# A change to a kernel

A Trainium2 kernel in Tile for eight cores. Each change is traced through the code before it is run; then its result is given, and at the end why.

## The inputs

From the reference program:

~~~python
kernel_name = 'mk_decoder_postln_d1_seqx_r8_066f24'
~~~

The reference program's inputs, by name, type and shape, before any split over the cores:

~~~text
x: bfloat16 [4, 256, 256]
ctx_512: bfloat16 [4, 256, 64]
L0_attn_w_qkv: bfloat16 [768, 256]
L0_attn_b_qkv: bfloat16 [768]
L0_attn_w_out: bfloat16 [256, 256]
L0_attn_b_out: bfloat16 [256]
L0_xattn_W0: bfloat16 [8, 64, 32]
L0_xattn_a_self0: bfloat16 [8, 32]
L0_xattn_a_neigh0: bfloat16 [8, 32]
L0_xattn_b0: bfloat16 [8, 32]
L0_xattn_W1: bfloat16 [8, 256, 32]
L0_xattn_a_self1: bfloat16 [8, 32]
L0_xattn_a_neigh1: bfloat16 [8, 32]
L0_xattn_b1: bfloat16 [8, 32]
L0_ffn_gate_w: bfloat16 [16, 256]
L0_ffn_expert_gate_w: bfloat16 [16, 176, 256]
L0_ffn_expert_up_w: bfloat16 [16, 176, 256]
L0_ffn_expert_down_w: bfloat16 [16, 256, 176]
L0_ffn_shared_gate_w: bfloat16 [704, 256]
L0_ffn_shared_up_w: bfloat16 [704, 256]
L0_ffn_shared_down_w: bfloat16 [256, 704]
L0_ffn_shared_expert_gate_w: bfloat16 [1, 256]
~~~

## The kernel

This version passes the check below. Parts that the changes do not touch are left out, as marked.

~~~python
import numpy as np, ml_dtypes
from concourse import mybir, bass
from concourse.libnrt import PhysicalAddress, logical_to_physical_core_id, get_dma_mask_from_physical
BF = mybir.dt.bfloat16
F32 = mybir.dt.float32
ALU = mybir.AluOpType
ACT = mybir.ActivationFunctionType
AX = mybir.AxisListType
NEG = -1.0e30
def input_shard_spec():
    b = ("core_a", "core_b")
    c = ("core_a", "core_b", "hbm")
# ... lines 13 to 27 left out
def tables():
    bf = ml_dtypes.bfloat16
    ident = np.eye(128, dtype=np.float32)
    P = np.arange(128)
    dcol = 0.2 * ((P % 32)[:, None] == np.arange(8)[None]).astype(np.float32)
    ctab = np.concatenate([ident, dcol], 1).astype(np.float32).astype(bf)
    freq = 10000.0 ** (-(np.arange(16) // 2) / 8.0)
    cs = lambda pos: (np.cos(pos[:, None] * freq[None]), np.sin(pos[:, None] * freq[None]))
    (c0, s0), (c1, s1) = cs(P), cs(P + 128)
    dg = [((P % 32) == gg + 2 * (P // 32)).astype(np.float32)[:, None] for gg in range(2)]
    e8 = ((P % 32) == 8).astype(np.float32)[:, None]
    ctf = np.concatenate([c0, c1, s0, s1] + dg + [e8], 1).astype(np.float32)
    pt, pf = [], []
# ... lines 41 to 47 left out
    crow = np.concatenate([((P % 32) == gg + 2 * (P // 32)) for gg in range(2)] + [(P % 32) == 8])[None].astype(np.float32).astype(bf)
    return ctab, ctf, crow, np.stack(pt).astype(np.float32).astype(bf), np.stack(pf).astype(np.float32)
def kernel(tc, ins, outs):
    nc = tc.nc
    V, S, P, T, SP = nc.vector, nc.scalar, nc.gpsimd, nc.tensor, nc.sync
# ... lines 53 to 60 left out
    with tc.sbuf_pool(name="sb", bufs=1) as sb, tc.sbuf_pool(name="wk", bufs=3) as wk, \
            tc.psum_pool(name="pp", bufs=1) as pp:
        cnt = [0]
        def pt(bank, shape, dt=F32):
            cnt[0] += 1
            return pp.tile(list(shape), dt, name=f"p{cnt[0]}b{bank}", offset=2048 * bank)
        mine1 = sb.tile([128, 1760], BF, name="mine1")
        every1 = sb.tile([128, 8, 1760], BF, name="every1")
        mine2 = sb.tile([128, 896], BF, name="mine2")
        every2 = sb.tile([128, 8, 896], BF, name="every2")
# ... lines 71 to 74 left out
        psp = SP.partition_id()
        xb = sb.tile([128, 2, 256], BF, name="xb")
        SP.dma_start(out=xb[:], in_=g("x")[0].rearrange("(t p) d -> p t d", p=128))
        ctab = sb.tile([128, 136], BF, name="ctab")
        S.dma_start(out=ctab[:], in_=ctab_d[:, :])
        pexp = sb.tile([128, 1], F32, name="pexp")
        V.memset(pexp[:], -0.5)
        epst = sb.tile([128, 1], F32, name="epst")
        V.memset(epst[:], 1e-5)
        dum = sb.tile([128, 2], F32, name="dum")
        S.activation(out=dum[:, 0:1], in_=pexp[:], func=ACT.Exp)
        ctf = sb.tile([128, 67], F32, name="ctf")
# ... lines 87 to 93 stand in the diff
        ctxb = sb.tile([128, 2, 64], BF, name="ctxb")
        S.dma_start(out=ctxb[:], in_=g("ctx_512")[0].rearrange("(t p) d -> p t d", p=128))
        W0 = sb.tile([65, 8, 32], BF, name="W0")
        P.dma_start(out=W0[0:64], in_=g("L0_xattn_W0").rearrange("h f o -> f h o"))
        crow = sb.tile([1, 384], BF, name="crow")
        ab0 = sb.tile([64, 2, 256], BF, name="ab0")
        P.dma_start(out=ab0[:, 0, :], in_=g("L0_xattn_a_self0").rearrange("(t h) o -> t (h o)", t=1).to_broadcast([64, 256]))
        P.dma_start(out=ab0[:, 1, :], in_=g("L0_xattn_a_neigh0").rearrange("(t h) o -> t (h o)", t=1).to_broadcast([64, 256]))
        xo = sb.tile([128, 256], BF, name="xo")
        cxo = sb.tile([128, 64], BF, name="cxo")
# ... lines 104 to 109 stand in the diff
        rows = sb.tile([1, 4, 256], BF, name="rows")
        wg = sb.tile([110, 2, 4, 256], BF, name="wg")
        for i, (ne, ns) in enumerate((("L0_ffn_expert_gate_w", "L0_ffn_shared_gate_w"), ("L0_ffn_expert_up_w", "L0_ffn_shared_up_w"))):
            ev = g(ne).rearrange("e f h -> (e f) h")
            SP.dma_start(out=wg[:, i, 0:3, :], in_=ev[0:330, :].rearrange("(c p) h -> p c h", p=110))
            SP.dma_start(out=wg[0:22, i, 3, :], in_=ev[330:352, :])
            SP.dma_start(out=wg[22:110, i, 3, :], in_=g(ns)[:, :])
        dn = sb.tile([32, 8, 528], BF, name="dn")
        dv = g("L0_ffn_expert_down_w").rearrange("(r e) d f -> e d r f", e=2)
        for e in range(2):
            SP.dma_start(out=dn[:, :, e * 176:(e + 1) * 176], in_=dv[e])
        SP.dma_start(out=dn[:].rearrange("d (q j) f -> d q (j f)", j=2)[:, :, 352:528], in_=g("L0_ffn_shared_down_w").rearrange("d (q f) -> d q f", q=4))
        wout = sb.tile([128, 2, 256], BF, name="wout")
        SP.dma_start(out=wout[:], in_=g("L0_attn_w_out").rearrange("(t p) d -> p t d", p=128))
        SP.dma_start(out=rows[:, 1, :], in_=g("L0_attn_b_out").rearrange("(t f) -> t f", t=1))
        SP.dma_start(out=crow[:], in_=crow_d[:, :])
        SP.dma_start(out=W0[64:65], in_=g("L0_xattn_b0").rearrange("(t h) o -> t h o", t=1))
        SP.dma_start(out=rows[:, 3, :], in_=g("L0_xattn_b1").rearrange("(t h) o -> t (h o)", t=1))
        W1 = sb.tile([128, 2, 8, 32], BF, name="W1")
        for c in range(2):
            SP.dma_start(out=W1[:, c, :, :], in_=g("L0_xattn_W1")[:, c * 128:(c + 1) * 128, :].rearrange("h p o -> p h o"))
        ab1 = sb.tile([128, 2, 256], BF, name="ab1")
        SP.dma_start(out=ab1[:, 0, :], in_=g("L0_xattn_a_self1").rearrange("(t h) o -> t (h o)", t=1).to_broadcast([128, 256]))
        SP.dma_start(out=ab1[:, 1, :], in_=g("L0_xattn_a_neigh1").rearrange("(t h) o -> t (h o)", t=1).to_broadcast([128, 256]))
        gw = sb.tile([17, 256], BF, name="gw")
        SP.dma_start(out=gw[0:16, :], in_=g("L0_ffn_gate_w")[:, :])
        SP.dma_start(out=gw[16:17, :], in_=g("L0_ffn_shared_expert_gate_w")[:, :])
        ident = ctab[:, 0:128]
        dcol = ctab[:, 128:136]
        cosK = ctf[:, 0:32].rearrange("p (c j) -> p c j", c=2)
        sinK = ctf[:, 32:64].rearrange("p (c j) -> p c j", c=2)
        mask_q = ptab[:, 0:256]
        maskT0, maskT1 = ptab[:, 256:320], ptab[:, 320:384]
        def st(shape, dt, name):
            return sb.tile(shape, dt, name=name)
        ones = st([1, 256], BF, "ones")
        scr = st([128, 512], BF, "scr")
        permb = st([128, 128], BF, "permb")
        Ka = st([128, 2, 16, 32], BF, "Ka")
        Qa = st([128, 16, 32], BF, "Qa")
        Va = st([128, 2, 16, 17], BF, "Va")
        PT0 = st([128, 4, 2, 2, 128], BF, "PT0")
# ... lines 152 to 158 stand in the diff
        QT = [st([128, 2, 128], BF, f"QT{i}") for i in range(2)]
        QT2 = [st([128, 2, 128], BF, f"QT2{i}") for i in range(2)]
        kt = [st([128, 2, 16, 8, 2], F32, f"kt{i}") for i in range(2)]
        qt = [st([128, 16, 8, 2], F32, f"qt{i}") for i in range(2)]
        ctS = st([65, 2, 2, 64], BF, "ctS")
        cto = st([64, 128], BF, "cto")
        wst0 = st([64, 2, 8], BF, "wst0")
        wst1 = st([128, 2, 2, 8], BF, "wst1")
        pr0 = st([64, 2, 8, 32], F32, "pr0")
        pr1 = st([128, 2, 2, 8, 32], F32, "pr1")
        wtp = [st([(64, 128)[l], l + 1, 4, 32], BF, f"wtp{l}") for l in range(2)]
        wsp = [st([(64, 128)[l], l + 1, 2, 4, 32], BF, f"wsp{l}") for l in range(2)]
# ... lines 171 to 174 left out
        fl = [st([128, 2, 8, 32], BF, f"fl{l}") for l in range(2)]
        gwT = st([128, 2, 17], BF, "gwT")
        hid = [st([128, 880], BF, f"hid{q}") for q in range(4)]
        ctSf = ctS[:].rearrange("f p c r -> f (p c r)")
        Qaf = Qa[:].rearrange("p h j -> p (h j)")
        Qa4 = Qa[:].rearrange("p (t i) j -> p t i j", t=4)
        MM = dict(skip_group_check=True)
        with tc.collective(replica_groups=[list(range(8))], shared_outs=[every1[:], every2[:], pair[:], every[:]], sems=4) as cc, \
# ... lines 183 to 188 stand in the diff
            P.memset(Qa[:, :, 16:32], 0.0)
            P.memset(Va[:, :, :, 16:17], 1.0)
            def warm(n, bank, c=512):
# ... lines 192 to 241 stand in the diff
                    T.transpose(ps[:, c * 110:(c + 1) * 110], wg[:, i, c, k * 128:(k + 1) * 128], ident[0:110, 0:110])
                S.copy(out=mine1[:, (i * 2 + k) * 440:(i * 2 + k + 1) * 440], in_=ps[:])
            def prepL(l, bank):
                ps = pt(bank, (128, 2, 128))
                for gg in range(2):
                    T.matmul(ps[:, gg, :], lhsT=crow[:, gg * 128:(gg + 1) * 128], rhs=ones[:, 0:128], start=(gg == 0), stop=False, **MM)
                def go(rhs_k, k, defer=False):
                    ev = lambda: V.tensor_copy(out=Lt[l][:], in_=ps[:])
                    for gg in range(2):
                        T.matmul(ps[:, gg, :], lhsT=wsp[l][:, k, gg].rearrange("f i r -> f (i r)"), rhs=rhs_k, start=False, stop=(k == l), **MM)
                    if k == l:
                        if defer:
# ... lines 254 to 256 left out
            def prepR(l, bank):
                ps = pt(bank, (128, 256))
                T.matmul(ps[:], lhsT=crow[:, 256:384], rhs=ones[:], start=True, stop=False, **MM)
                def go(rhs_k, defer=False):
                    def ev():
                        V.tensor_copy(out=Rt[l][:], in_=ps[:])
                    for k in range(l + 1):
                        T.matmul(ps[:], lhsT=wtp[l][:, k].rearrange("f i r -> f (i r)"), rhs=rhs_k(k), start=False, stop=(k == l), **MM)
                    if defer:
                        return ev
                    ev()
                return go
            def upair(l, i, bank):
                ps = pt(bank, (128, 2, 256))
                for gg in range(2):
                    T.matmul(ps[:, gg, :], lhsT=Lt[l][32 * i:32 * i + 32, gg, :], rhs=Rt[l][32 * i:32 * i + 32, :], start=(gg == 0), stop=True, tile_position=(32 * i, 0), **MM)
                return ps
            def relu8(dst, ps):
                S.activation(out=dst, in_=ps[:], func=ACT.Relu, scale=0.8)
            def wstart(l, i, bank, ps=None):
                first = ps is None
                if first:
                    ps = pt(bank, (128, 2, 256))
                w0 = 32 * ((i + 1) % 4)
                for j in range(2):
                    T.matmul(ps[:, j, :], lhsT=dcol[w0:w0 + 32, 2 * i + j:2 * i + j + 1].to_broadcast([32, 128]), rhs=Rt[l][w0:w0 + 32, :], start=(first and j == 0), stop=not first, tile_position=(w0, 0), **MM)
                return ps
            def wadd(ps=None, bank=None):
                first = ps is None
                if first:
                    ps = pt(bank, (128, 2, 256))
                T.matmul(ps[:], lhsT=ident, rhs=Ab[:].unsqueeze(1).to_broadcast([128, 2, 256]), start=first, stop=not first, **MM)
# ... lines 289 to 307 stand in the diff
                sq[q] = ps = pt(bank, (128, 2, 2, 256))
# ... lines 309 to 330 stand in the diff
            S.copy(out=QT[1][:], in_=qtp[:, 2:4])
            with nc.allow_low_precision("attention vectors as bf16 matmul operands"):
                V.tensor_reduce(out=wst0[:], in_=pr0[:], axis=AX.X, op=ALU.add)
            P.tensor_copy(out=wtp[0][:, 0, :, 0:8], in_=wst0[:, 1, :].unsqueeze(1).to_broadcast([64, 4, 8]))
            P.tensor_copy(out=wsp[0][:, 0, :, :, 8], in_=wst0[:, 0, :].rearrange("f (i g) -> f g i", g=2))
            def scores(q):
                t0, i0 = q // 2, 2 * (q % 2)
                ps = sq[q]
                for tt in range(2):
                    for b in range(2):
                        r0 = 32 * (i0 + b)
# ... lines 342 to 355 stand in the diff
                c0 = ps[:, :, 0:256].rearrange("p b (t n) -> p b t n", t=2)
                c1 = ps[:, :, 256:384].rearrange("p b (t n) -> p b t n", t=2)
                for b in range(2):
                    T.matmul(c0[:, b, :, 0:64], lhsT=ident, rhs=maskT0.unsqueeze(1).to_broadcast([128, 2, 64]), start=True, stop=False, **MM)
                    T.matmul(c1[:, b], lhsT=ident, rhs=maskT1.unsqueeze(1).to_broadcast([128, 2, 64]), start=False, stop=False, **MM)
                for tt in range(2):
                    for b in range(2):
                        r0 = 32 * (i0 + b)
                        T.matmul(c0[:, b, tt, :], lhsT=KT[t0][r0:r0 + 32, tt, 0:128], rhs=QT2[t0][r0:r0 + 32, tt, :], start=False, stop=True, tile_position=(r0, 0), **MM)
                    for b in range(2):
                        r0 = 32 * (i0 + b)
                        T.matmul(c1[:, b, tt, :], lhsT=KT[t0][r0:r0 + 32, tt, 128:256], rhs=QT2[t0][r0:r0 + 32, tt, 64:128], start=False, stop=True, tile_position=(r0, 0), **MM)
                S.activation(out=PT0[:, q], in_=c0, func=ACT.Exp, scale=0.25)
                S.activation(out=PT1[:, q, :, :, 64:128], in_=c1, func=ACT.Exp, scale=0.25)
            def pvmm(q):
                t0, i0 = 2 * (q // 2), 2 * (q % 2)
                for b in range(2):
                    for tt in range(2):
                        h = 4 * (t0 + tt) + i0 + b
                        T.matmul(op[:, h, :], lhsT=PT0[:, q, b, tt, :], rhs=Va[:, 0, h, :], start=(h == 0), stop=False, **MM)
# ... lines 376 to 438 stand in the diff
            V.tensor_tensor(out=ob[:], in0=op[:, :, 0:16], in1=rd[:].unsqueeze(2).to_broadcast([128, 16, 16]), op=ALU.mult)
            ops_ = pt(0, (128, 2, 128), BF)
            obf = ob[:].rearrange("p h d -> p (h d)")
            for k in range(2):
                T.transpose(ops_[:, k, :], obf[:, k * 128:(k + 1) * 128], ident)
            f0p = pt(6, (128, 2, 256))
            for sl_ in range(2):
                T.matmul(f0p[:, sl_, :], lhsT=ctSf[:, sl_ * 128:(sl_ + 1) * 128], rhs=W0[:].rearrange("f h o -> f (h o)"), start=(sl_ == 0), stop=True, **MM)
            f0v = f0p[:].rearrange("p s (h o) -> p s h o", o=32)
            S.copy(out=fh[0][:, :, :, 0:32], in_=f0v)
            f0s = st([128, 2, 8, 32], F32, "f0s")
            S.copy(out=f0s[:], in_=f0v)
            rps = pt(3, (128, 2, 32), BF)
# ... lines 452 to 458 stand in the diff
            V.scalar_tensor_tensor(out=e0[:, 0, 1], in0=u0[0][:, 1], scalar=0.2, in1=r0_[:, 1], op0=ALU.mult, op1=ALU.add)
            for k in range(2):
# ... lines 461 to 470 stand in the diff
                if stt is None:
                    stt = st([128, 1, 6], F32, "st" + nm)
                    V.bn_stats(out=stt[:, 0, :], in_=src)
                V.bn_aggr(out=mv[:], in_=stt[:])
                rs = st([128, 1], F32, "rstd" + nm)
                ve = st([128, 1], F32, "ve" + nm)
                V.tensor_scalar(out=ve[:], in0=mv[:, 1:2], scalar1=1e-5, scalar2=None, op0=ALU.add)
                P.tensor_tensor(out=rs[:], in0=ve[:], in1=pexp[:], op=ALU.pow)
# ... lines 479 to 481 left out
            V.tensor_reduce(out=ymx[:], in_=y[:], axis=AX.X, op=ALU.max)
            yc = st([128, 256], F32, "yc")
            V.tensor_scalar(out=yc[:].rearrange("n (p c r) -> n c p r", p=2, c=2), in0=y[:].rearrange("n (c p r) -> n c p r", c=2, p=2),
                            scalar1=ymx[:, 0:1], scalar2=None, op0=ALU.subtract)
            Ab = st([128, 256], BF, "Ab")
            V.tensor_scalar(out=Ab[:], in0=yc[:], scalar1=rs1[:, 0:1], scalar2=1e10, op0=ALU.mult, op1=ALU.mult)
            nb1 = st([128, 1], F32, "nb1")
# ... lines 489 to 494 stand in the diff
            h1 = st([128, 256], F32, "h1")
            st2 = st([128, 2, 6], F32, "st2")
            class Gat:
                def __init__(self, l, zpair):
                    self.l, self.zpair, self.z, self.a = l, zpair, {}, {}
                    self.hp, self.ex = [None, None], {}
                    self.hb = ((5, 6), (7, 6))[l]
# ... lines 502 to 504 left out
                def B(self, i):
                    if i < 3:
                        ps = pt(self.zb[i % 2], (128, 2, 2, 128))
                        for j in range(2):
                            for s in range(2):
                                T.matmul(ps[:, j, s, :], lhsT=self.z[i][j][:, s * 128:(s + 1) * 128], rhs=ident, start=(j == 0 and s == 0), stop=True, **MM)
                        aT = wk.tile([128, 2, 2, 128], BF, name="aT", tag="aT")
# ... lines 512 to 515 left out
                    for j in range(2):
                        ps = pt((self.zb[1], self.zl)[j], (128, 2, 128))
                        for s in range(2):
                            T.matmul(ps[:, s, :], lhsT=self.z[i][j][:, s * 128:(s + 1) * 128], rhs=ident, start=(s == 0), stop=True, **MM)
                        aT = wk.tile([128, 2, 128], BF, name="aH", tag="aH")
# ... lines 521 to 531 left out
                def X(self, k):
                    cs = slice(k * 128, (k + 1) * 128)
                    ps = pt((7, 4)[k], (128, 128), BF)
                    T.transpose(ps[:], h0[:, cs], ident)
                    if k == 0:
                        S.copy(out=h0T[:, cs], in_=ps[:])
                    else:
                        V.tensor_copy(out=h0T[:, cs], in_=ps[:])
                def E1(self, k):
                    hp, l = self.hp[k], self.l
                    cs = slice(k * 128, (k + 1) * 128)
                    rd = wk.tile([128, 4], F32, name="rdt", tag="rdt")
                    V.reciprocal(out=rd[:], in_=hp[:, :, 32])
                    num, rdb = hp[:, :, 0:32], rd[:].unsqueeze(2).to_broadcast([128, 4, 32])
                    mn = wk.tile([128, 4, 32], F32, name="mn", tag="mn")
                    V.scalar_tensor_tensor(out=mn[:], in0=num, scalar=0.0, in1=rdb, op0=ALU.min, op1=ALU.mult)
                    ee = wk.tile([128, 4, 32], F32, name="ee", tag="ee")
                    S.activation(out=ee[:], in_=mn[:], func=ACT.Exp)
                    hx = wk.tile([128, 4, 32], F32, name="hx", tag="hx")
                    V.tensor_tensor(out=hx[:], in0=num, in1=rdb, op=ALU.mult)
                    if l == 1:
                        V.scalar_tensor_tensor(out=hx[:], in0=hx[:], scalar=0.0, in1=x1m[:, cs].rearrange("p (h o) -> p h o", o=32), op0=ALU.max, op1=ALU.add)
# ... lines 554 to 556 left out
                def E2(self, k):
                    cs = slice(k * 128, (k + 1) * 128)
                    ee, hx = self.ex[k]
                    if self.l == 0:
                        V.scalar_tensor_tensor(out=h0[:, cs].rearrange("p (h o) -> p h o", o=32), in0=ee[:], scalar=-1.0, in1=hx[:], op0=ALU.add, op1=ALU.max)
                    else:
                        V.tensor_tensor(out=h1[:, cs], in0=ee[:].rearrange("p h o -> p (h o)"), in1=hx[:].rearrange("p h o -> p (h o)"), op=ALU.add)
                def bn(self, k):
                    V.bn_stats(out=st2[:, k, :], in_=h1[:, k * 128:(k + 1) * 128])
            def zgen(i, src, act):
                if i == 3:
                    out_ = []
                    for j in range(2):
                        z = wk.tile([128, 256], BF, name="zh", tag="zh")
                        mx = wk.tile([128, 1], F32, name="mh", tag="mh")
                        a, b = src(j)
                        V.tensor_tensor_reduce(out=z[:], in0=a, in1=b, scale=1.0, scalar=-3e38, op0=ALU.add, op1=ALU.max, accum_out=mx[:])
                        zs = wk.tile([128, 256], BF, name="zsh", tag="zsh")
# ... lines 575 to 577 left out
                z = wk.tile([128, 2, 256], BF, name="z", tag="z")
                mx = wk.tile([128, 2], F32, name="mx", tag="mx")
                for j in range(2):
                    a, b = src(j)
                    V.tensor_tensor_reduce(out=z[:, j, :], in0=a, in1=b, scale=1.0, scalar=-3e38, op0=ALU.add, op1=ALU.max, accum_out=mx[:, j:j + 1])
                zs = wk.tile([128, 2, 256], BF, name="zs", tag="zs")
                if act:
                    nm = wk.tile([128, 1], F32, name="nm", tag="nm")
                    V.tensor_scalar(out=nm[:], in0=mx[:, 1:2], scalar1=-1.0, scalar2=None, op0=ALU.mult)
# ... lines 587 to 590 left out
            def zp0(i):
                return zgen(i, lambda j: (W0p[i][:, j, :], e0[:, i, j, :]) if i in W0p else (e0[:, i, j, :], Ab[:]), 1 if i in (1, 2) else 0)
            g0 = Gat(0, zp0)
            W1p = {}
            wadd(W0p[1])
            g0.A(0)
            g0.A(1)
            g0.B(0)
            wadd(W0p[2])
            g0.A(2)
            g0.B(1)
            wadd(W0p[3])
# ... lines 603 to 611 stand in the diff
            W1p[0] = wadd(bank=2)
            g0.E2(0)
            g0.X(0)
            pl1 = prepL(1, 1)
            g0.E1(1)
            pl1(h0T[:, 0:128], 0)
            warm(1, 0, 384)
            g0.E2(1)
            g0.X(1)
            pr1f = prepR(1, 5)
            for arm in tc.SwitchCoreId([mybir.EngineType.Pool]):
# ... lines 623 to 627 left out
                cc.remote_dma_fused([
                    bass.RemoteDMATransfer(dma_engine_mask=m_, srcs=[h0T[:]], dsts=[bass.Dst(pair[:, me % 2, :], rid=a_.rid, pnc=a_.pnc, write_sem=cc.sems[2].sem)], alu_op=bass.HOSTGEN_ALU_COPY)
                    for m_, a_ in ((pm, pa), (sm, paS))])
            pl1(h0T[:, 128:256], 1)
            W1f = lambda k: W1[:, k].rearrange("f h o -> f (h o)")
# ... lines 633 to 635 left out
            def R(i):
                rl[i] = wk.tile([128, 2, 256], F32, name="r", tag="r")
# ... lines 638 to 644 left out
            W1p[1] = wadd(bank=3)
            f1p = pt(6, (128, 2, 256))
            for s in range(2):
                T.matmul(f1p[:, s, :], lhsT=ones[:, 0:128], rhs=rows[:, 3, :], start=(s == 0), stop=False, **MM)
            warm(2, 4)
            cc.wait_inc(cc.sems[2], 16, acquire=[pair[:]])
            pr1f(lambda k: prv[:, :, k, :])
            warm(2, 7)
            def U(i):
                u1[i] = upair(1, i, i % 2)
            def W(i):
                if i not in W1p:
                    W1p[i] = wadd(bank=2 + i % 2)
                wstart(1, i, None, W1p[i])
# ... lines 659 to 661 left out
            R(0)
            U(1)
            W(1)
            R(1)
# ... lines 666 to 670 left out
            R(2)
            W(2)
            f1v = f1p[:].rearrange("p s (h o) -> p s h o", o=32)
            S.copy(out=fh[1][:, :, :, 0:32], in_=f1v)
            S.copy(out=f0s[:], in_=f1v)
            P.tensor_tensor(out=fl[1][:], in0=f0s[:], in1=fh[1][:, :, :, 0:32], op=ALU.subtract)
# ... lines 677 to 679 left out
            R(3)
# ... lines 681 to 704 left out
            P.tensor_scalar(out=rsh[:], in0=rs[:], scalar1=0.5, scalar2=None, op0=ALU.mult)
            x2 = st([128, 256], F32, "x2")
            P.tensor_scalar(out=x2[:], in0=h1[:], scalar1=mu, scalar2=rs[:, 0:1], op0=ALU.subtract, op1=ALU.mult)
            x2h = st([128, 256], BF, "x2h")
            P.tensor_copy(out=x2h[:], in_=x2[:])
            x2m = st([128, 256], BF, "x2m")
            P.tensor_tensor(out=x2m[:], in0=x2[:], in1=x2h[:], op=ALU.subtract)
            warm(5, 1)
            hT_ = []
            for n, (src, eng) in enumerate(((hch, S.copy), (hcl, V.tensor_copy))):
                xp = pt(n, (128, 2, 128), BF)
                for k in range(2):
                    T.transpose(xp[:, k, :], src[:, k * 128:(k + 1) * 128], ident)
                xt = st([128, 2, 128], BF, f"hcT{n}")
                eng(out=xt[:], in_=xp[:])
# ... lines 720 to 724 left out
            def G1(r, i, k):
                if k == 0:
                    gus[r, i] = pt(GB[r % 3][i], (128, 512))
                T.matmul(gus[r, i][:, 0:440], lhsT=x2T[:, k, :], rhs=every1[:, r, (i * 2 + k) * 440:(i * 2 + k + 1) * 440], start=(k == 0), stop=(k == 1))
# ... lines 729 to 732 left out
            def Gs(r):
                sls[r] = sl = wk.tile([128, 440], F32, name="sl", tag="sl", bufs=5)
                S.activation(out=sl[:], in_=gus[r, 0][:, 0:440], func=ACT.Silu, scale=rs[:, 0:1])
            def P1(r):
                sus[r] = su = wk.tile([128, 440], BF, name="su", tag="su")
                V.tensor_tensor(out=su[:], in0=gus[r, 1][:, 0:440], in1=sls[r][:], op=ALU.mult)
            def P2(r):
                for a, b, e, o in SEG(r):
                    V.tensor_scalar(out=hid[r // 2][:, o:o + b - a], in0=sus[r][:, a:b], scalar1=wm[:, e:e + 1], scalar2=None, op0=ALU.mult)
            ups = {}
            def Gc(r):
                ups[r] = up = wk.tile([128, 440], F32, name="up", tag="up")
                S.copy(out=up[:], in_=gus[r, 1][:, 0:440])
            def Gh(r):
                up = ups.get(r, gus[r, 1])
                for a, b, e, o in SEG(r):
                    V.scalar_tensor_tensor(out=hid[r // 2][:, o:o + b - a], in0=up[:, a:b], scalar=wm[:, e:e + 1], in1=sls[r][:, a:b], op0=ALU.mult, op1=ALU.mult)
            def Hh(r):
                hps = pt({4: 1, 6: 6, 7: 1}.get(r, 0), (128, 4, 128))
                q, j = divmod(r, 2)
                n = 3 + j
                for c in range(n):
                    o = OFF[3 * j + c]
                    T.matmul(hps[:, c, :], lhsT=hid[q][:, o:o + 128], rhs=permb[:], start=(c == 0), stop=True, **MM)
                hts[r] = hT = wk.tile([128, 4, 128], BF, name="hT", tag="hT")
                S.copy(out=hT[:, 0:n], in_=hps[:, 0:n])
            def D(r):
                q, j = divmod(r, 2)
                for c in range(3 + j):
                    n = 7 * q + 3 * j + c
                    T.matmul(y2[:], lhsT=hts[r][0:112 if c == 3 else 128, c, :], rhs=every2[0:112 if c == 3 else 128, :, n * 32:(n + 1) * 32], start=False, stop=(r == 7 and c == 3), **MM)
# ... lines 764 to 766 left out
            cc.wait_inc(cc.sems[0], 16, acquire=[every1[:]])
            cc.wait_inc(cc.sems[1], 16, acquire=[every2[:]])
# ... lines 769 to 792 left out
            V.tensor_scalar(out=den[:], in0=th[:, 1:17], scalar1=-1.0, scalar2=1.0, op0=ALU.mult, op1=ALU.add)
            V.reciprocal(out=den[:], in_=den[:])
            V.scalar_tensor_tensor(out=den[:], in0=th[:, 1:17], scalar=1.0, in1=den[:], op0=ALU.add, op1=ALU.mult)
            wm = st([128, 17], F32, "wm")
            ws = st([128, 1], F32, "ws")
            V.scalar_tensor_tensor(out=wm[:, 0:16], in0=rep[:], scalar=-2e38, in1=den[:], op0=ALU.is_le, op1=ALU.mult, accum_out=ws[:])
            V.tensor_scalar(out=wm[:, 16:17], in0=th[:, 0:1], scalar1=1.0, scalar2=rsh[:, 0:1], op0=ALU.add, op1=ALU.mult)
            V.reciprocal(out=ws[:], in_=ws[:])
            V.tensor_scalar(out=wm[:, 0:16], in0=wm[:, 0:16], scalar1=ws[:, 0:1], scalar2=rs[:, 0:1], op0=ALU.mult, op1=ALU.mult)
# ... lines 802 to 842 left out
            V.tensor_scalar(out=res[:], in0=y2[:], scalar1=mv[:, 0:1], scalar2=rs[:, 0:1], op0=ALU.subtract, op1=ALU.mult)
            for arm in tc.SwitchCoreId([mybir.EngineType.Pool]):
# ... lines 845 to 848 left out
                for c in range(2):
                    cc.remote_dma_fused([
                        bass.RemoteDMATransfer(dma_engine_mask=1 << ms[e], srcs=[res[16 * e + 8 * c:16 * e + 8 * c + 8, :]], dsts=[bass.Dst(every[base + 16 * c:base + 16 * c + 8, e, :], rid=pa.rid, pnc=pa.pnc, write_sem=cc.sems[3].sem)], alu_op=bass.HOSTGEN_ALU_COPY)
                        for e in range(8)])
                if me == 0:
                    cc.wait_inc(cc.sems[3], 128, acquire=[every[:]])
        SP.dma_start(out=out.rearrange("b (q e) d -> (b q) (e d)", e=8), in_=every[:].rearrange("q e d -> q (e d)"))
~~~

## The check

Each version is built for the chip and then run in the instruction-level simulator with its race detector on. The run must end, and the outputs must be finite and agree with the reference within bounds. A version can fail by a data race, a semaphore race, a deadlock, NaN or inf, wrong values, a read of memory that it has not written, or a refusal by the build. The simulator fills memory that was never written with NaN and refuses most reads of bytes that still belong to an earlier tile. Tile gives a tile its slot at its first write; tiles of one tag take their slots in the order in which the code first writes them, while other ready work may be reordered; a deadlock over slots is found when the kernel is built.

## Change 1, to the kernel above

~~~diff
--- before.py
+++ after.py
@@ -87,7 +87,7 @@
         S.dma_start(out=ctf[:], in_=ctf_d[:, :])
         wqkv = sb.tile([128, 6, 256], BF, name="wqkv")
         wq_v = g("L0_attn_w_qkv").rearrange("(t p) d -> p t d", p=128)
-        SP.dma_start(out=wqkv[:, 2:6, :], in_=wq_v[:, 2:6, :])
+        SP.dma_start(out=wqkv[:, 2:4, :], in_=wq_v[:, 2:4, :])
         bq = sb.tile([1, 768], BF, name="bq")
         S.dma_start(out=bq[:], in_=g("L0_attn_b_qkv").rearrange("(t f) -> t f", t=1))
         SP.dma_start(out=wqkv[:, 0:2, :], in_=wq_v[:, 0:2, :])
@@ -104,6 +104,7 @@
         SP.dma_start(out=xo[:], in_=g("x")[0].rearrange("(c p q) d -> p c q d", c=2, p=2)[bass.ds(psp % 2, 1)].rearrange("a c q d -> (a c) q d"))
         ptab = sb.tile([128, 384], BF, name="ptab")
         ptf = sb.tile([128, 2, 16], F32, name="ptf")
+        SP.dma_start(out=wqkv[:, 4:6, :], in_=wq_v[:, 4:6, :])
         SP.dma_start(out=ptf[:].rearrange("p t j -> p (t j)"), in_=ptf_d[bass.ds(psp % 2, 1), :, :].rearrange("a p f -> (a p) f"))
         SP.dma_start(out=ptab[:], in_=ptab_d[bass.ds(psp % 2, 1), :, :].rearrange("a p f -> (a p) f"))
         SP.dma_start(out=cxo[:], in_=g("ctx_512")[0].rearrange("(c p q) d -> p c q d", c=2, p=2)[bass.ds(psp % 2, 1)].rearrange("a c q d -> (a c) q d"))
@@ -152,7 +153,8 @@
         PT1 = st([128, 4, 2, 2, 128], BF, "PT1")
         xT = st([128, 2, 256], BF, "xT")
         xTo = st([128, 2, 2, 64], BF, "xTo")
-        wkvT = st([128, 2, 512], BF, "wkvT")
+        wkT = st([128, 2, 256], BF, "wkT")
+        wvT = st([128, 2, 256], BF, "wvT")
         wqT = st([128, 2, 256], BF, "wqT")
         woT = st([128, 2, 256], BF, "woT")
         KT = [st([128, 2, 256], BF, f"KT{i}") for i in range(2)]
@@ -183,6 +185,7 @@
                 tc.manual_schedule(engines={mybir.EngineType.PE, mybir.EngineType.DVE, mybir.EngineType.Activation, mybir.EngineType.Pool}):
             V.memset(scr[:], 0.25)
             V.memset(ones[:], 1.0)
+            V.memset(ctS[64:65], 1.0)
             V.memset(every[:], 0.0)
             P.memset(Ka[:, :, :, 16:32], 0.0)
             P.memset(Ka[:, :, :, 16:17], 1.0)
@@ -192,50 +195,20 @@
                 ps = pt(bank, (128, 512))
                 for _ in range(n):
                     T.matmul(ps[:, 0:c], lhsT=scr[:, 0:128], rhs=scr[:, 0:c], start=True, stop=True, **MM)
-            warm(5, 7)
-            V.memset(ctS[64:65], 1.0)
+            warm(4, 7)
             xTp = pt(0, (128, 2, 256), BF)
             for k in range(2):
                 for t in range(2):
                     T.transpose(xTp[:, k, t * 128:(t + 1) * 128], xb[:, t, k * 128:(k + 1) * 128], ident)
             V.tensor_copy(out=xT[:], in_=xTp[:])
-            for k in range(2):
-                wps = pt(1 + k, (128, 512), BF)
-                for t in range(4):
-                    T.transpose(wps[:, t * 128:(t + 1) * 128], wqkv[:, 2 + t, k * 128:(k + 1) * 128], ident)
-                if k == 0:
-                    S.copy(out=wkvT[:, 0], in_=wps[:])
-                else:
-                    V.tensor_copy(out=wkvT[:, 1], in_=wps[:])
-            wqp = pt(3, (128, 2, 256), BF)
-            for k in range(2):
-                for t in range(2):
-                    T.transpose(wqp[:, k, t * 128:(t + 1) * 128], wqkv[:, t, k * 128:(k + 1) * 128], ident)
-            S.copy(out=wqT[:], in_=wqp[:])
-            cps = pt(4, (64, 256), BF)
-            for t in range(2):
-                T.transpose(cps[:, t * 128:(t + 1) * 128], ctxb[:, t, :], ident)
-            V.tensor_copy(out=ctS[0:64].rearrange("f p c r -> f c p r"), in_=cps[:].rearrange("f (c p r) -> f c p r", c=2, p=2))
-            kv = [pt(5 + c, (128, 512)) for c in range(2)]
-            xop = pt(7, (128, 2, 128), BF)
-            def vcopy(c):
-                S.copy(out=Va[:, c, :, 0:16], in_=kv[c][:, 256:512].rearrange("p (h d) -> p h d", d=16))
-            for c in range(2):
-                T.matmul(kv[c][:], lhsT=ones[:, 0:128], rhs=bq[:, 256:768], start=True, stop=False)
+            def wtr(t0, bank):
+                ps = pt(bank, (128, 2, 256), BF)
                 for k in range(2):
-                    T.matmul(kv[c][:], lhsT=xT[:, k, c * 128:(c + 1) * 128], rhs=wkvT[:, k, :], start=False, stop=(k == 1))
-                vcopy(c)
-                if c == 0:
-                    for k in range(2):
-                        T.transpose(xop[:, k, :], xo[:, k * 128:(k + 1) * 128], ident)
-                    S.copy(out=xTo[:].rearrange("p k c r -> p k (c r)"), in_=xop[:])
-            qp = pt(0, (128, 256))
-            T.matmul(qp[:], lhsT=ones[:, 0:128], rhs=bq[:, 0:256], start=True, stop=False)
-            for k in range(2):
-                T.matmul(qp[:], lhsT=xTo[:, k, :, :].rearrange("p c r -> p (c r)"), rhs=wqT[:, k, :], start=False, stop=(k == 1))
-            P.tensor_tensor(out=pr0[:], in0=W0[0:64].unsqueeze(1).to_broadcast([64, 2, 8, 32]), in1=ab0[:].rearrange("f t (h o) -> f t h o", o=32), op=ALU.mult)
-            P.memset(wtp[0][:], 0.0)
-            P.memset(wsp[0][:], 0.0)
+                    for t in range(2):
+                        T.transpose(ps[:, k, t * 128:(t + 1) * 128], wqkv[:, t0 + t, k * 128:(k + 1) * 128], ident)
+                return ps
+            V.tensor_copy(out=wkT[:], in_=wtr(2, 1)[:])
+            S.copy(out=wqT[:], in_=wtr(0, 3)[:])
             def ffw(i, k, bank):
                 ps = pt(bank, (128, 440), BF)
                 for c in range(4):
@@ -289,19 +262,39 @@
                 return ps
             def rope_mul(dst, src, tb):
                 V.tensor_tensor(out=dst.rearrange("p h d w -> p h (d w)"), in0=src.rearrange("p (h j) -> p h j", j=16), in1=tb.unsqueeze(1).to_broadcast([128, 16, 16]), op=ALU.mult)
-            def rope_add(eng, dst, a, b):
+            def rope_add(eng, dst, a, b, eng2=None):
                 eng.tensor_tensor(out=dst[:, :, 0:8], in0=a[:, :, :, 0], in1=b[:, :, :, 1], op=ALU.subtract)
-                eng.tensor_tensor(out=dst[:, :, 8:16], in0=b[:, :, :, 0], in1=a[:, :, :, 1], op=ALU.add)
-            rope_mul(kt[0][:, 0], kv[0][:, 0:256], cosK[:, 0, :])
-            rope_mul(kt[1][:, 0], kv[0][:, 0:256], sinK[:, 0, :])
-            rope_add(P, Ka[:, 0], kt[0][:, 0], kt[1][:, 0])
-            rope_mul(kt[0][:, 1], kv[1][:, 0:256], cosK[:, 1, :])
-            rope_mul(kt[1][:, 1], kv[1][:, 0:256], sinK[:, 1, :])
-            rope_add(P, Ka[:, 1], kt[0][:, 1], kt[1][:, 1])
+                (eng2 or eng).tensor_tensor(out=dst[:, :, 8:16], in0=b[:, :, :, 0], in1=a[:, :, :, 1], op=ALU.add)
+            def proj(bank, lhs, wT, col):
+                ps = pt(bank, (128, 256))
+                T.matmul(ps[:], lhsT=ones[:, 0:128], rhs=bq[:, col:col + 256], start=True, stop=False)
+                for k in range(2):
+                    T.matmul(ps[:], lhsT=lhs(k), rhs=wT[:, k, :], start=False, stop=(k == 1))
+                return ps
+            xc = lambda c: (lambda k: xT[:, k, c * 128:(c + 1) * 128])
+            for c in range(2):
+                kp = proj(5 + c, xc(c), wkT, 256)
+                rope_mul(kt[0][:, c], kp[:], cosK[:, c, :])
+                rope_mul(kt[1][:, c], kp[:], sinK[:, c, :])
+                if c == 0:
+                    rope_add(P, Ka[:, 0], kt[0][:, 0], kt[1][:, 0])
+            xop = pt(7, (128, 2, 128), BF)
+            for k in range(2):
+                T.transpose(xop[:, k, :], xo[:, k * 128:(k + 1) * 128], ident)
+            S.copy(out=xTo[:].rearrange("p k c r -> p k (c r)"), in_=xop[:])
+            qp = proj(0, lambda k: xTo[:, k, :, :].rearrange("p c r -> p (c r)"), wqT, 0)
             rope_mul(qt[0][:], qp[:], ptf[:, 0, :])
             rope_mul(qt[1][:], qp[:], ptf[:, 1, :])
+            rope_add(P, Ka[:, 1], kt[0][:, 1], kt[1][:, 1], V)
             rope_add(V, Qa[:], qt[0][:], qt[1][:])
+            S.copy(out=wvT[:], in_=wtr(4, 2)[:])
+            for c in range(2):
+                vp = proj((1, 3)[c], xc(c), wvT, 512)
+                S.copy(out=Va[:, c, :, 0:16], in_=vp[:].rearrange("p (h d) -> p h d", d=16))
+            P.tensor_tensor(out=pr0[:], in0=W0[0:64].unsqueeze(1).to_broadcast([64, 2, 8, 32]), in1=ab0[:].rearrange("f t (h o) -> f t h o", o=32), op=ALU.mult)
             P.memset(PT1[:, :, :, :, 0:64], 0.0)
+            P.memset(wtp[0][:], 0.0)
+            P.memset(wsp[0][:], 0.0)
             for l in range(2):
                 P.memset(fh[l][:, :, :, 32:33], 1.0)
             def masks(q, bank):
@@ -309,22 +302,17 @@
                 for b in range(2):
                     T.matmul(ps[:, b], lhsT=ident, rhs=mask_q.unsqueeze(1).to_broadcast([128, 2, 256]), start=True, stop=False, **MM)
             sq = {}
-            ffw(0, 0, 3)
-            warm(2, 7)
             ktp = pt(4, (128, 4, 256), BF)
             qtp = pt(5, (128, 4, 128), BF)
             def ktr(c):
                 for t in range(4):
                     T.transpose(ktp[:, t, c * 128:(c + 1) * 128], Ka[:, c].rearrange("p h j -> p (h j)")[:, t * 128:(t + 1) * 128], ident)
-            cop = pt(6, (64, 128), BF)
-            T.transpose(cop[:], cxo[:], ident)
-            S.copy(out=cto[:], in_=cop[:])
             ktr(0)
-            masks(0, 0)
             ktr(1)
             for t in range(4):
                 T.transpose(qtp[:, t, :], Qaf[:, t * 128:(t + 1) * 128], ident)
-            masks(1, 2)
+            masks(0, 0)
+            masks(1, 6)
             V.tensor_copy(out=KT[0][:], in_=ktp[:, 0:2])
             S.copy(out=QT[0][:], in_=qtp[:, 0:2])
             S.copy(out=KT[1][:], in_=ktp[:, 2:4])
@@ -342,14 +330,14 @@
                         T.matmul(ps[:, b, tt, :], lhsT=QT[t0][r0:r0 + 32, tt, :], rhs=KT[t0][r0:r0 + 32, tt, :], start=False, stop=True, tile_position=(r0, 0), **MM)
                 with nc.allow_low_precision("softmax max rounded to bf16"):
                     V.tensor_reduce(out=Qa4[:, 2 * t0:2 * t0 + 2, i0:i0 + 2, 16].rearrange("p t i -> p i t"), in_=ps[:], axis=AX.X, op=ALU.max, negate=True)
-            def requeue(t0, bank):
-                ps = pt(bank, (128, 2, 128), BF)
+            def requeue(q):
+                t0, i0 = q // 2, 2 * (q % 2)
+                ps = pt(2, (128, 2, 128), BF)
+                r = slice(32 * i0, 32 * i0 + 64)
                 for t in range(2):
-                    T.transpose(ps[:, t, :], Qaf[:, (2 * t0 + t) * 128:(2 * t0 + t + 1) * 128], ident)
-                if t0 == 0:
-                    S.copy(out=QT2[t0][:], in_=ps[:])
-                else:
-                    V.tensor_copy(out=QT2[t0][:], in_=ps[:])
+                    c0 = (2 * t0 + t) * 128 + 32 * i0
+                    T.transpose(ps[r, t, :], Qaf[:, c0:c0 + 64], ident)
+                S.copy(out=QT2[t0][r], in_=ps[r])
             def pass2(q, bank):
                 t0, i0 = q // 2, 2 * (q % 2)
                 ps = pt(bank, (128, 2, 512))
@@ -376,63 +364,53 @@
                         T.matmul(op[:, h, :], lhsT=PT1[:, q, b, tt, :], rhs=Va[:, 1, h, :], start=False, stop=True, **MM)
             scores(0)
             scores(1)
-            ffw(0, 1, 5)
-            ffw(1, 0, 4)
-            ffw(1, 1, 7)
-            cc.remote_dma_broadcast_einops(every1[:], mine1[:], remote_sem=cc.sems[0], repeat="R p f -> S p R f")
-            P.memset(wtp[1][:], 0.0)
-            P.memset(wsp[1][:], 0.0)
+            cps = pt(3, (64, 256), BF)
             for t in range(2):
-                P.tensor_tensor(out=pr1[:, t], in0=W1[:], in1=ab1[:, t, :].rearrange("f (h o) -> f h o", o=32).unsqueeze(1).to_broadcast([128, 2, 8, 32]), op=ALU.mult)
-            OFF = (0, 128, 256, 496, 624, 752, 384)
-            dnv = dn[:].rearrange("d (q j) f -> d q (j f)", j=2)
-            dps = pt(6, (128, 28, 32), BF)
-            for n in range(28):
-                q, m = divmod(n, 7)
-                T.transpose(dps[:, n, :], dnv[:, q, OFF[m]:OFF[m] + 128], ident[0:32, 0:32])
+                T.transpose(cps[:, t * 128:(t + 1) * 128], ctxb[:, t, :], ident)
+            S.copy(out=ctS[0:64].rearrange("f p c r -> f c p r"), in_=cps[:].rearrange("f (c p r) -> f c p r", c=2, p=2))
+            ffw(0, 0, 2)
+            requeue(0)
             masks(2, 0)
             scores(2)
-            requeue(0, 7)
-            masks(3, 2)
+            pass2(0, 4)
+            cop = pt(3, (64, 128), BF)
+            T.transpose(cop[:], cxo[:], ident)
+            S.copy(out=cto[:], in_=cop[:])
+            requeue(1)
+            masks(3, 6)
             scores(3)
-            S.copy(out=mine2[:], in_=dps[:].rearrange("p c d -> p (c d)"))
-            cc.remote_dma_broadcast_einops(every2[:], mine2[:], remote_sem=cc.sems[1], repeat="R p f -> S p R f")
-            pra = st([128, 4, 8, 16], F32, "pra")
-            prb = st([128, 4, 8, 8], F32, "prb")
-            prv1 = pr1[:].rearrange("f t k h o -> f (t k) h o")
-            P.tensor_tensor(out=pra[:], in0=prv1[:, :, :, 0:16], in1=prv1[:, :, :, 16:32], op=ALU.add)
-            P.tensor_tensor(out=prb[:], in0=pra[:, :, :, 0:8], in1=pra[:, :, :, 8:16], op=ALU.add)
-            pass2(0, 4)
-            pass2(1, 0)
-            wops = pt(7, (128, 2, 256), BF)
+            op = pt(3, (128, 16, 17))
+            pass2(1, 4)
+            pvmm(0)
+            requeue(2)
+            pass2(2, 0)
+            wops = pt(2, (128, 2, 256), BF)
             for k in range(2):
                 for t in range(2):
                     T.transpose(wops[:, k, t * 128:(t + 1) * 128], wout[:, t, k * 128:(k + 1) * 128], ident)
-            requeue(1, 2)
             V.tensor_copy(out=woT[:], in_=wops[:])
-            warm(1, 3)
-            op = pt(3, (128, 16, 17))
-            pvmm(0)
-            pass2(2, 4)
             pvmm(1)
-            pass2(3, 0)
+            requeue(3)
+            pass2(3, 6)
             prepL(0, 2)(cto[:], 0)
-            evR = prepR(0, 6)(lambda k: ctSf[0:64], defer=True)
+            evR = prepR(0, 4)(lambda k: ctSf[0:64], defer=True)
+            evR()
             pvmm(2)
             y = pt(5, (128, 256))
             for k in range(2):
                 T.matmul(y[:, k * 128:(k + 1) * 128], lhsT=xTo[:, k].rearrange("p c r -> p (c r)"), rhs=ident, start=(k == 0), stop=False, **MM)
             T.matmul(y[:], lhsT=ones[:, 0:128], rhs=rows[:, 1, :], start=False, stop=False, **MM)
+            u0 = {0: upair(0, 0, 1)}
+            r0_ = wk.tile([128, 2, 256], F32, name="r", tag="r")
             pvmm(3)
-            evR()
-            u0 = {0: upair(0, 0, 7)}
-            warm(1, 1)
-            with nc.allow_low_precision("attention vectors as bf16 matmul operands"):
-                V.tensor_reduce(out=wst1[:].rearrange("f t k h -> f (t k) h"), in_=prb[:], axis=AX.X, op=ALU.add)
-            P.tensor_copy(out=wtp[1][:, :, :, 0:8], in_=wst1[:, 1].unsqueeze(2).to_broadcast([128, 2, 4, 8]))
-            P.tensor_copy(out=wsp[1][:, :, :, :, 8], in_=wst1[:, 0].rearrange("f k (i g) -> f k g i", g=2))
-            r0_ = wk.tile([128, 2, 256], F32, name="r", tag="r")
             relu8(r0_[:], u0[0])
+            P.memset(wtp[1][:], 0.0)
+            P.memset(wsp[1][:], 0.0)
+            for t in range(2):
+                P.tensor_tensor(out=pr1[:, t], in0=W1[:], in1=ab1[:, t, :].rearrange("f (h o) -> f h o", o=32).unsqueeze(1).to_broadcast([128, 2, 8, 32]), op=ALU.mult)
+            pra = st([128, 4, 8, 16], F32, "pra")
+            prb = st([128, 4, 8, 8], F32, "prb")
+            prv1 = pr1[:].rearrange("f t k h o -> f (t k) h o")
             rd = st([128, 16], F32, "rd")
             V.reciprocal(out=rd[:], in_=op[:, :, 16])
             ob = st([128, 16, 16], BF, "ob")
@@ -452,7 +430,6 @@
             for k in range(2):
                 T.transpose(rps[:, k, 0:17], gw[:, k * 128:(k + 1) * 128], ident[0:17, 0:17])
             S.copy(out=gwT[:], in_=rps[:, :, 0:17])
-            warm(1, 1, 256)
             oT = st([128, 2, 128], BF, "oT")
             V.scalar_tensor_tensor(out=e0[:, 0, 0], in0=u0[0][:, 0], scalar=0.2, in1=r0_[:, 0], op0=ALU.mult, op1=ALU.add)
             V.tensor_copy(out=oT[:], in_=ops_[:])
@@ -461,10 +438,21 @@
                 T.matmul(y[:], lhsT=oT[:, k, :], rhs=woT[:, k, :], start=False, stop=(k == 1), **MM)
             W0p = {}
             for i in (1, 2, 3):
-                u0[i] = upair(0, i, (1, 0, 6)[i - 1])
-                W0p[i] = wstart(0, i, (2, 4, 7)[i - 1])
+                u0[i] = upair(0, i, (7, 0, 6)[i - 1])
+                W0p[i] = wstart(0, i, (2, 4, 1)[i - 1])
                 relu8(e0[:, i], u0[i])
-            warm(6, 3)
+            ffw(0, 1, 3)
+            ffw(1, 0, 3)
+            ffw(1, 1, 3)
+            cc.remote_dma_broadcast_einops(every1[:], mine1[:], remote_sem=cc.sems[0], repeat="R p f -> S p R f")
+            OFF = (0, 128, 256, 496, 624, 752, 384)
+            dnv = dn[:].rearrange("d (q j) f -> d q (j f)", j=2)
+            dps = pt(3, (128, 28, 32), BF)
+            for n in range(28):
+                q, m = divmod(n, 7)
+                T.transpose(dps[:, n, :], dnv[:, q, OFF[m]:OFF[m] + 128], ident[0:32, 0:32])
+            S.copy(out=mine2[:], in_=dps[:].rearrange("p c d -> p (c d)"))
+            cc.remote_dma_broadcast_einops(every2[:], mine2[:], remote_sem=cc.sems[1], repeat="R p f -> S p R f")
             S.copy(out=permb[:].rearrange("p (e q) -> p e q", e=8), in_=ident.rearrange("p (q e) -> p e q", e=8))
             def ln_stats(src, nm, stt=None):
                 mv = st([128, 2], F32, "mv" + nm)
@@ -489,6 +477,8 @@
             P.tensor_tensor(out=nb1[:], in0=mv[:, 0:1], in1=rs1[:], op=ALU.mult)
             P.tensor_scalar(out=nb1[:], in0=nb1[:], scalar1=-1.0, scalar2=-1.0, op0=ALU.mult, op1=ALU.add)
             P.tensor_tensor(out=fl[0][:], in0=f0s[:], in1=fh[0][:, :, :, 0:32], op=ALU.subtract)
+            P.tensor_tensor(out=pra[:], in0=prv1[:, :, :, 0:16], in1=prv1[:, :, :, 16:32], op=ALU.add)
+            P.tensor_tensor(out=prb[:], in0=pra[:, :, :, 0:8], in1=pra[:, :, :, 8:16], op=ALU.add)
             x1m = st([128, 256], F32, "x1m")
             S.activation(out=x1m[:], in_=y[:], func=ACT.Identity, bias=nb1[:, 0:1], scale=rs1[:, 0:1])
             h0 = st([128, 256], BF, "h0")
@@ -603,9 +593,13 @@
             g0.C(0)
             g0.A(3)
             g0.B(2)
-            warm(1, 1)
+            warm(1, 7)
             g0.C(1)
             g0.B(3)
+            with nc.allow_low_precision("attention vectors as bf16 matmul operands"):
+                V.tensor_reduce(out=wst1[:].rearrange("f t k h -> f (t k) h"), in_=prb[:], axis=AX.X, op=ALU.add)
+            P.tensor_copy(out=wtp[1][:, :, :, 0:8], in_=wst1[:, 1].unsqueeze(2).to_broadcast([128, 2, 4, 8]))
+            P.tensor_copy(out=wsp[1][:, :, :, :, 8], in_=wst1[:, 0].rearrange("f k (i g) -> f k g i", g=2))
             g0.E1(0)
             g0.C(2)
             g0.C(3)
~~~

### Trace

**1. Hunks in order.**
- The `wqkv` load splits into 2:4, 0:2 and, later on SP, 4:6.
- `wkvT` becomes `wkT` and `wvT`.
- The `ctS[64:65]` memset moves up. `warm(5, 7)` becomes `warm(4, 7)`.
- Projections are rebuilt through `wtr` (banks 1, 3, 2) and `proj` (banks 5, 6, 0, 1, 3).
- `rope_add` gains `eng2`. The Pool work on `pr0`, `wtp[0]` and `wsp[0]` moves down.
- `masks(1, ...)` goes from bank 2 to bank 6. `requeue` works on one head group, in bank 2, with partition halves.
- The attention sequence is reordered. Three `ffw` calls, `dps` and both broadcasts move after `W0p`.
- `u0[1]` goes from bank 1 to 7, and `W0p[3]` from 7 to 1.
- The `pra`/`prb` and `wst1` work moves later. `warm(1, 1)` becomes `warm(1, 7)`.

**2. Weights and projections.** Does each transpose read loaded blocks? `wtr(2, 1)` reads blocks 2,3, `wtr(0, 3)` reads 0,1, and `wtr(4, 2)` reads 4,5. The three loads cover all six. In `wtr`, k=0,t=0 fills columns 0:128 and k=1,t=1 fills `ps[:, 1, 128:256]`; the bf16 tile takes 1024 bytes.

`proj` takes `bq` at 256 for K, 0 for Q and 512 for V, which matches these blocks. `xc` passes `c` as an argument, so there is no late binding. Each `proj` starts with `start=True`, one group to a bank. The shapes agree with the old `kv[c]` halves.

**3. Rope and Pool order.** `rope_add(P, Ka[:, 1], ..., V)` gives Pool columns 0:8 and Vector columns 8:16: disjoint bytes, SBUF operands, all starting at partition 0. `ktr(1)` reads them later, with Tile's dependencies covering both writers.

`wtp[0]` and `wsp[0]` are cleared after `PT1`, still before `P.tensor_copy(out=wtp[0]...`. Those pieces touch the same partitions per Q7 core, and Tile tracks the overlap anyway. `pr0` precedes the reduce into `wst0`.

**4. Early banks.** Could a tile need a bank whose last reader stands later in the code, which could be a deadlock?
- Bank 0: `xTp` (read into `xT`), `qp` (two `rope_mul`), then `masks(0, 0)`, which covers 0 and 1.
- Bank 1: K weights, `vp` c=0 (copied to `Va`), then the masks.
- Banks 6 and 7: `kp` c=1, and warm then `xop`; both are read before `masks(1, 6)`.
- Banks 4 and 5: `ktp` is 2048 bytes, `qtp` 1024; `kp` c=0 in bank 5 was read earlier.
- Bank 3: Q weights, then `vp` c=1, then `cps`.

Every reader precedes the next occupant.

**5. `requeue(q)`.** For q=0: t0=0, i0=0, r=0:64, c0=0 and 128. For q=1: i0=2, r=64:128, c0=64 and 192. For q=3: t0=1, i0=2, c0=320 and 448, so 448:512 is the last slice and is in bounds.

Column c0+32b+j is head i0+b at j, landing on partition 32(i0+b)+j. `pass2` reads `QT2[t0][r0:r0+32, tt, :]` with r0=32(i0+b), so the half written for q is exactly the half read for q. Column 16 was written by `scores(q)`, called before `requeue(q)` for every q: 0 and 1 first, then 2 before `requeue(2)`, and 3 before `requeue(3)`.

Is the output at partition 64 legal? The transpose has K=128, M=64, N=128, giving a [64,128] bf16 output, with even unit-step runs. The Trainium skill's TensorE page takes the column tile from the output's start partition, and 64 is an allowed start. No `tile_position` is passed; whether the builder derives it is not shown. `S.copy` reads only `ps[r]`, so the unwritten half is never read.

**6. Attention banks.**
- 0,1: `sq[0]`, `sq[2]`, `pass2(2, 0)`; then bank 1 `u0[0]`, bank 0 `ops_`.
- 6,7: `sq[1]`, `sq[3]`, `pass2(3, 6)`; then bank 6 `f0p`, bank 7 `u0[1]`.
- 4,5: `ktp`/`qtp`, `pass2(0)`, `pass2(1)`; then `prepR` in 4 and `y` in 5.
- 2: `wvT` source, `ffw(0, 0)`, `requeue(0)`, `(1)`, `(2)`, `wops`, `requeue(3)`, `prepL`, `W0p[1]`.
- 3: `cps`, `cop`, `op`, `rps`, three `ffw`, `dps`.

`scores(2)` is issued before `pass2(2, 0)`, `scores(3)` before `pass2(3, 6)`. `evR()` follows at once, so bank 4 is free for `W0p[2]`. `op` is created before `pvmm(0)`; its first matmul has h=0 and `start=True`, and nothing else starts a group in bank 3 until `ob` has read it.

In `pass2`, the two row tiles b=0 and b=1 go to separate 2 KiB banks, so the page's collision between row tiles in one bank is avoided.

**7. Swap of banks 1 and 7.** `W0p[3]` takes bank 1 after `u0[0]`. Its readers, `relu8(r0_[:], u0[0])` and both `e0[:, 0, ...]` instructions, precede `wstart`. `u0[1]` in bank 7 is read by its own `relu8`; `u0[2]` follows `ops_`, copied to `oT`; `u0[3]` follows `f0p`, copied twice.

`W0p[3]` stays live until `g0.A(3)`. Would `g0.B(0)` or `B(1)` claim bank 1 before that? Their bank is `self.zb[i % 2]`, set in lines left out. If bank 1 were in layer 0's `zb`, `B(0)` or `B(1)` would wait on PE for a tile whose `wadd(W0p[3])` stands later on the same queue. The printed lines do not say so. They do show `hb` at 5,6, and the moved warm-up leaves bank 1 for bank 7, whose `u0[1]` is finished. `prepL(1, 1)` takes bank 1 after A(3). This stays open without evidence of failure.

**8. Broadcasts.** `ffw(0, 1, 3)`, `(1, 0, 3)` and `(1, 1, 3)` each write and are copied by S before the next takes bank 3. With `ffw(0, 0, 2)`, all four 440-column slices of `mine1` (1760) exist before the first broadcast; `mine2` receives 28*32=896 columns before the second. The waits on `sems[0]` and `sems[1]` still come much later, and each semaphore still has one broadcast. The S copies they need do not depend on later Pool work, so no cycle forms with `rs`.

**9. Late layer-1 attention work.** Pool runs the memsets, `pr1`, then after `fl[0]` the `pra` and `prb` additions. Vector's `wst1` reduce follows `g0.B(3)`, still under `allow_low_precision`. Pool then fills `wtp[1]` and `wsp[1]`, with `pl1(h0T[:, 0:128], 0)` and `pr1f` after. `pra` is written before `prb` reads it. Removed names `kv` and `vcopy` have no printed use left; `OFF` is still assigned before `Hh`.

**10. ctS and r.** `ctS` row 64 is set by Vector at the start and rows 0:64 by S from `cps`; `prepR(0, 4)` and `f0p` come after both. `r0_` is the first tile of tag "r", written by `relu8`, and `R(i)` comes later, so slot order holds. SBUF size does not change: 1024 columns split into two times 512.

**11. Weighing.** No certain fault appears. The riskiest new access is the half transpose into `ps[r, t, :]`; `S.copy(out=QT2[t0][r], in_=ps[r])` and the r0 slice in `pass2` close its data. What remains is an unseen `zb` (deadlock) and the tile position at partition 64 (build). The forecast is a pass.

Verdict before the run: it passes the check (chance of passing: 77 in 100).

### Result

The version passed the check.

## Why change 1 passed

A near version read memory that it had not written, or went out of bounds:

~~~text
concourse.bass_interp.WorkerFailure: Worker process crashed during simulation: 1 (exit code 1), 2 (exit code 1), 3 (exit code 1), 4 (exit code 1), 5 (exit code 1), 6 (exit code 1), 7 (exit code 1), 8 (exit code 1)
Worker 1 raised RuntimeError: Attempt to read data for sbuf tensor ctS_198 (id: 61) accessed memory that's partially uninitialized
(The other workers' errors are in this exception's `raised`, and on stderr.)
~~~

From that version to this one:

~~~diff
--- before.py
+++ after.py
@@ -186,4 +186,5 @@
             V.memset(scr[:], 0.25)
             V.memset(ones[:], 1.0)
+            V.memset(ctS[64:65], 1.0)
             V.memset(every[:], 0.0)
             P.memset(Ka[:, :, :, 16:32], 0.0)
~~~

The place where the near version broke is row 64 of `ctS`, the constant row that pairs with the bias row `W0[64:65]`. The change deletes the old `V.memset(ctS[64:65], 1.0)` after `warm(5, 7)`. It also moves the context copy, and that copy writes only `ctS[0:64]`. Among printed readers, `prepR(0, 4)` takes `ctSf[0:64]`, but the `f0p` matmul takes `lhsT=ctSf[:, sl_ * 128:(sl_ + 1) * 128]`, all 65 rows.

The new `V.memset(ctS[64:65], 1.0)` beside the `ones` memset writes the missing row, and Tile orders `f0p` after both writers.

The near version differs only by lacking that line, and its message names `ctS_198` as "partially uninitialized". That fits rows 0 to 63 written and row 64 not. The message does not name the reader; the `f0p` matmul is likely. The deciding rule, that most reads of unwritten bytes are refused, comes from the check and this message.

The banks, the half-head `requeue` and the late broadcasts also passed in the simulator, which settles nothing about the chip.

The trace in hindsight. Step 10 decided it: row 64 "is set by Vector at the start", rows 0:64 come from the copy of `cps`, and `f0p` follows both. Step 11 ranked the half transpose as riskiest, whereas the near version broke at `ctS`; step 10 had already closed that. 

Step 7 rested on the left-out `zb` and left bank 1 open; the passing build shows no slot deadlock there. Step 5 left the tile position at partition 64 open; the build accepted it.

To carry over. When a block is moved or rewritten and a tile is filled by separate writes of different partition ranges, check that every range a later matmul reads, including a constant bias row, still has its writer.
